# A change to a kernel

A Trainium2 kernel in raw Bass. Each change is traced through the code before it is run; then its result is given, and at the end why.

## The inputs

The reference program's inputs, by name, type and shape:

~~~text
x: float32 [32, 128, 512]
itok_B_0_7: int32 [32]
itok_B_0_8: int32 [32]
condB_tauraws: float32 [32]
cond_256: float32 [32, 128]
condB_bn2: float32 [32]
cond_1024: float32 [32, 512]
condB_zX: float32 [32]
condB_zY: float32 [32]
condB_zR: float32 [32]
L0_cond_weight: float32 [8, 512, 512]
L0_cond_bias: float32 [8, 512]
L1_cond_W1: float32 [10, 512, 128]
L1_cond_b1: float32 [10, 128]
L1_cond_W2: float32 [10, 128, 512]
L1_cond_b2: float32 [10, 512]
L1_cond_gamma: float32 [10, 512]
L1_cond_beta: float32 [10, 512]
L2_cond_tau_ctx: float32 []
L2_cond_Wg: float32 [512, 1024]
L2_cond_bg: float32 [512]
L2_cond_Wn1: float32 [128, 512]
L2_cond_bn1: float32 [128]
L2_cond_Wsoma: float32 [512, 512]
L2_cond_bsoma: float32 [512]
L2_cond_Wtemp: float32 [512, 512]
L2_cond_btemp: float32 [512]
L2_cond_Wout: float32 [512, 512]
L2_cond_gamma: float32 [512]
L2_cond_beta: float32 [512]
~~~

## The kernel

This version passes the check below. Parts that the changes do not touch are left out, as marked.

~~~python
import concourse.bass as bass
from concourse import mybir
from contextlib import ExitStack
def cond_resid_kernel(nc, x, xt, subject, language, tau, wn2, bn2, blend, zx, zy, zr, l0_w, l0_b,
                      l1_w1, l1_b1, l1_w2, l1_b2, l1_gamma, l1_beta, tau_ctx, wg, cols, wn1,
                      wsoma, wtemp, wout, l2_gamma, l2_beta, out):
    f32, f32r, bf16, i32 = mybir.dt.float32, mybir.dt.float32r, mybir.dt.bfloat16, mybir.dt.int32
    ALU, ACT, AX = mybir.AluOpType, mybir.ActivationFunctionType, mybir.AxisListType
    P = 128
    NB, T, C = x.shape
    NP = NB // 2
    NS = l0_w.shape[0]
    NL, _, H1 = l1_w1.shape
    D = tau.shape[0]
    HN = wn1.shape[1]
    CC = C // P
    W2 = 2 * T
    Q = 8
    NK = T // Q
    KG = P // D
    NG = NK // KG
    QUAD = 32
# ... lines 23 to 27 left out
    with ExitStack() as ctx:
        def sb(name, shape, dt=f32):
            return ctx.enter_context(nc.sbuf_tensor(name, shape, dt))
        def sem(name):
            return ctx.enter_context(nc.semaphore(name))
        wg_r = sb("wg_r", [P, 2, 2 * CC, C], f32r)
        wsoma_r = sb("wsoma_r", [P, 2, CC, C], f32r)
        wn1_r = sb("wn1_r", [P, 2, CC, HN], f32r)
# ... lines 36 to 38 left out
        vj = sb("vj", [P, Q, C], f32r)
        w0_land = sb("w0_land", [P, CC // 2, C])
        w0_r = sb("w0_r", [P, 2, CC, C], f32r)
# ... lines 42 to 61 stand in the diff
        spread = sb("spread", [P, KG, Q])
        blend_n = sb("blend_n", [P, C])
        ctx_decay = sb("ctx_decay", [P, 2, T])
# ... lines 65 to 68 left out
        cols_t = sb("cols_t", [P, 3 * CC + 1])
        bg_c, bsoma_c, btemp_c, bn1_c = (cols_t[:, 0:CC], cols_t[:, CC:2 * CC], cols_t[:, 2 * CC:3 * CC],
                                         cols_t[:, 3 * CC:3 * CC + 1])
# ... lines 72 to 77 stand in the diff
        for name, width in (("u", NG * C), ("acc", CC * W2), ("soma", CC * W2), ("prod", 2 * C), ("nb", C), ("x3", C),
                            ("mix", 2 * P), ("mixt", P), ("mixi", P), ("h1T", W2), ("m", W2),
                            ("tg", 2 * W2), ("mn", 2 * D), ("small", 64), ("x2b", 4 * C),
# ... lines 81 to 103 left out
        xs = buf("xs").rearrange("p (r c) -> p r c", r=2)
        xT = buf("xT").rearrange("p (a t) -> p a t", a=CC)
        actT = buf("actT").rearrange("p (a t) -> p a t", a=CC)
        hT = buf("actT")[:, 0:T]
# ... lines 108 to 112 left out
        xh = sb("xh", [P, 2, CC, T], f32r)
# ... lines 114 to 121 left out
        def scratch(width, dt=f32):
            v = work[:, prep[0]:prep[0] + width]
            prep[0] += width
            assert prep[0] <= plan["small"][0]
# ... lines 126 to 148 stand in the diff
        h1T_ps, mt_ps = B_MOD[:, 0:W2], B_MOD[:, W2:2 * W2]
        mn_ps = B_MOD[:, 0:W2].rearrange("p (r t) -> p r t", r=2)
        hT_ps = B_A1[:, 0:T]
        RING = bank[4:6]
        G_ROWS = bank[6:8]
        STATES = ((bank[4], bank[5], bank[6], bank[4]), (bank[5], bank[4], bank[7], bank[5]))
        SPREADS = bank[6:8]
        ident_ready = sem("ident_ready")
        raw_loaded = [sem(f"raw_loaded_{n}") for n in ("wg_ctx", "wg_x", "wsoma", "wtemp", "wout")]
        hi_made = sem("hi_made")
# ... lines 159 to 169 stand in the diff
        achain = sem("act_step_done")
        expo_ready = sem("expo_ready")
        raw_decay = sem("raw_decay")
        blend_turned = sem("blend_turned")
        blend_soft = sem("blend_soft")
        blend_back = sem("blend_back")
# ... lines 176 to 189 stand in the diff
            h1_done h1_ready mod_done mt_ready m_ready msh_ready ms_ready mn_turned mn_ready
            z2_done z2_summed wg_done tg_ready gT_ready g_turned ghi_ready glo_ready
# ... lines 192 to 195 left out
        S = {n: sem(n) for n in names}
        def live(p):
# ... lines 198 to 208 stand in the diff
            ADDS[n + 1] = ADDS[n] + (len(W_TILES[n // 2]) if n >= 2 else 0)
# ... lines 210 to 212 left out
        def _(sp):
# ... lines 214 to 220 stand in the diff
                    return bass.ds(sp.value_load(ids_sb[0:1, 0, b:b + 1], min_val=0, max_val=NS - 1), 1)
                def language_of(b):
                    return bass.ds(sp.value_load(ids_sb[0:1, 1, b:b + 1], min_val=0, max_val=NL - 1), 1)
                def load_w0(p, r, half):
# ... lines 225 to 228 left out
                    blocks = slice(half * P * CC // 2, (half + 1) * P * CC // 2)
# ... lines 230 to 236 left out
                def load_x(p, r):
                    b = 2 * p + r
                    if past(p, 1):
                        sp.wait_ge(S["x2b_ready"], b - 1)
                        sp.wait_ge(S["x2T_turned"], b - 1)
                    sp.dma_start(xs[:, r], x[b:b + 1].rearrange("a t c -> (a t) c")).then_inc(S[f"x_loaded_{r}"], 16)
                def load_w1(p, r):
                    b = 2 * p + r
# ... lines 245 to 250 stand in the diff
                        sp.wait_ge(S["l1_done"], b)
                    sp.dma_start(w2_t[:, :], l1_w2[language_of(b)].rearrange("l h c -> (l h) c")).then_inc(S["w2_loaded"], 16)
# ... lines 253 to 262 left out
                def store(p, r):
                    b = 2 * p + r
                    sp.wait_ge(S["fin_ready"], b + 1)
# ... lines 266 to 286 stand in the diff
                        load_xT(i + 3, 0)
# ... lines 288 to 292 left out
        def _(pool):
            g_ = nc.gpsimd
# ... lines 295 to 315 left out
            def mask_spread():
                pool.wait_ge(raw_decay, 2)
                g_.affine_select(out=spread[:, :, :], in_=spread[:, :, :], compare_op=ALU.is_ge, fill=0.0, base=0,
                                 pattern=[[-D, KG], [0, Q]], channel_multiplier=1).then_inc(pool_done, 1)
                pool.wait_ge(pool_done, n_done + 1)
# ... lines 321 to 347 stand in the diff
                at_ = 0
                for k_, j in enumerate(W_TILES[w]):
                    width = NK * (Q - j)
                    dst = acc_q[:, 2 * half:2 * half + 2, :, NK * j:T]
                    src = prod[:, n % 2, at_:at_ + 4 * width].rearrange("p (a r t) -> p a r t", a=2, r=2)
                    before = ADDS[n] + k_
# ... lines 354 to 380 left out
                g_.tensor_copy(zb[:, r], zt[:, b:b + 1, :].rearrange("p a z -> p (a z)")).then_inc(S["zb_set"], 1)
# ... lines 382 to 386 left out
                g_.tensor_tensor(mixt, neigh[:, :], zb[:, r, 1:2].to_broadcast([P, P]), ALU.mult).then_inc(S["mix_set"], 1)
                g_.tensor_tensor(mixi, ident[:, :], zb[:, r, 0:1].to_broadcast([P, P]), ALU.mult).then_inc(S["mix_set"], 1)
                pool.wait_ge(S["mix_set"], 3 * b + 2)
                g_.tensor_tensor(mix[:, r], mixt, mixi, ALU.add).then_inc(S["mix_set"], 1)
            def neighbours(p, r):
# ... lines 392 to 394 left out
                    pool.wait_ge(S["out_stored"], 16 * b)
# ... lines 396 to 419 stand in the diff
                    mix_rows(i, 1)
                    rstd(mv_c, rs_c, 2, i, 0)
                    neighbours(i, 0)
                if i == -2:
# ... lines 424 to 430 stand in the diff
# ... lines 431 to 448 left out
# ... lines 449 to 458 stand in the diff
                    act.dma_start(dst, src).then_inc(const_loaded, 16)
                one(cols_t[:, :], cols)
                one(bl_raw[0:D, :], blend)
# ... lines 462 to 464 left out
                for dst, src in ((lnat[:, D:D + 1], tau), (bn2_c[:, :], bn2)):
                    one(dst, src.partition_broadcast(KG).rearrange("k (d a) -> k d a", a=1))
# ... lines 467 to 474 stand in the diff
                for a in range(CC):
                    a_.activation(parts[:, 0, a], raw[:, n % 2, a], ACT.Copy, scale=factor).then_inc(hi_made, 1)
            def w0_hi(p, r, half):
                b = 2 * p + r
                act.wait_ge(S["w0_loaded"], 32 * b + 16 * half + 16)
                if 2 * p + r:
                    act.wait_ge(S["l0_done"], b)
                a_.activation(w0_r[:, 0, half * CC // 2:(half + 1) * CC // 2], w0_land[:, :, :], ACT.Copy).then_inc(S["w0hi_ready"], 1)
            def x_hi(p, r):
                b = 2 * p + r
                act.wait_ge(S["xT_loaded"], 16 * (b + 1))
                if 2 * p + r:
                    act.wait_ge(S["l0_done"], b)
                a_.activation(xh[:, 0], xT, ACT.Copy).then_inc(S["xhi_ready"], 1)
            def x1_turned(p, r):
                b = 2 * p + r
                act.wait_ge(S["x1T_turned"], b + 1)
                if 2 * p + r:
                    act.wait_ge(S["l1_done"], b)
                a_.activation(actT, B_A1[:, :].rearrange("p (a t) -> p a t", a=CC), ACT.Copy).then_inc(S["x1T_ready"], 1)
# ... lines 495 to 501 stand in the diff
                if past(p, 1) and r == 0:
                    act.wait_ge(S["soma_done"], CC * p)
                a_.activation(x2h[:, 0, :, r * T:(r + 1) * T], B_A1[:, :].rearrange("p (a t) -> p a t", a=CC), ACT.Copy).then_inc(S["x2hi_ready"], 1)
# ... lines 505 to 512 left out
            def mod_hidden(p):
                act.wait_ge(S["h1_done"], p + 1)
                a_.activation(h1T, h1T_ps, ACT.Gelu, bias=bn1_c).then_inc(S["h1_ready"], 1)
# ... lines 516 to 552 left out
            def tn_copy(p, r):
                b = 2 * p + r
                act.wait_ge(S["spread_done"], NG * (b + 1))
                if r == 0:
                    act.wait_ge(S["acc_ready"], N_ADD * (p + 1))
                a_.activation(tn[:, r], SPREADS[r][:, :], ACT.Copy).then_inc(S["tn_ready"], 1)
            def t_hi(p, r):
                b = 2 * p + r
                act.wait_ge(S["temp_ready"], b + 1)
                if r == 0 and past(p, 1):
                    act.wait_ge(S["out_done"], b)
                a_.activation(th[:, 0, :, r], temp_q[:, r], ACT.Copy).then_inc(S["thi_ready"], 1)
# ... lines 565 to 587 left out
            def exps():
# ... lines 589 to 594 left out
                a_.activation(alpha_ctx, lnat[:, D + 1:D + 2], ACT.Exp).then_inc(achain, 1)
            def mod_weights():
                act.wait_ge(wn1_loaded, 16)
# ... lines 598 to 629 stand in the diff
# ... lines 630 to 634 left out
                if live(i + 1):
# ... lines 636 to 638 left out
# ... lines 639 to 664 stand in the diff
                if live(i + 1):
                    soma_gelu(i + 1, 2)
                    soma_gelu(i + 1, 3)
# ... lines 668 to 677 stand in the diff
# ... lines 678 to 686 left out
# ... lines 687 to 693 stand in the diff
                done[0] += 1
                dve.wait_ge(dchain, done[0])
            def lo_parts(n):
                _, parts, factor = MATRICES[n]
                for a in range(CC):
                    dve.wait_ge(hi_made, CC * n + a + 1)
                    v_.scalar_tensor_tensor(parts[:, 1, a], raw[:, n % 2, a], factor, parts[:, 0, a].bitcast(f32),
                                            ALU.mult, ALU.subtract).then_inc(lo_made, 1)
            def w0_lo(p, r, half):
                b = 2 * p + r
# ... lines 704 to 730 stand in the diff
                link(v_.tensor_copy(zt[:, :, 1], zraw[:, 1]))
# ... lines 732 to 737 stand in the diff
                link(v_.tensor_scalar(btemp_c, btemp_c, 0.5, None, ALU.mult))
                link(v_.tensor_scalar(e_k[:, 1:2], e_p, NK - 1, None, ALU.bitwise_and))
                link(v_.tensor_copy(k_f, e_k[:, 1:2]))
# ... lines 741 to 748 left out
                link(v_.tensor_scalar(keep, decay[:, :, :], 0.0, None, ALU.is_ge))
                link(v_.tensor_scalar(decay[:, :, :], decay[:, :, :], 0.0, None, ALU.max))
                link(v_.tensor_tensor(decay[:, :, :], decay[:, :, :],
# ... lines 752 to 762 stand in the diff
                for r in range(KG):
                    v_.tensor_tensor(bl_rep[:, :, r], bl_t, bl_m.unsqueeze(2).to_broadcast([P, CC, D]), ALU.mult).then_inc(blend_soft, 1)
            def decays():
# ... lines 766 to 768 left out
                link(v_.tensor_tensor(decay[:, :, :], decay[:, :, :], keep, ALU.mult))
# ... lines 770 to 794 stand in the diff
                v_.bn_stats(st_a, xs[:, r]).then_inc(S["st1_ready"], 1)
# ... lines 796 to 838 left out
                v_.scalar_tensor_tensor(g_a, tg[:, a % 2], 1.0, g_a, ALU.add, ALU.mult).then_inc(S["gT_ready"], 1)
# ... lines 840 to 848 left out
            def state_weights_lo(p, r):
                dve.wait_ge(S["amathi_ready"], 2 * p + r + 1)
                v_.tensor_tensor(amath[:, 1], amat, amath[:, 0].bitcast(f32), ALU.subtract).then_inc(S["amatlo_ready"], 1)
            def g_lo(p, r):
# ... lines 853 to 860 stand in the diff
                    dve.wait_ge(S["acc_ready"], N_ADD * p + ADDS[n - 1])
                at_ = 0
                for j in W_TILES[w]:
                    width = NK * (Q - j)
                    src = RING[n % 2][:, at_:at_ + 4 * width].rearrange("p (a r t) -> p a r t", a=2, r=2)
                    if n < 2:
                        dst = acc_q[:, 2 * half:2 * half + 2]
                    else:
                        dst = prod[:, n % 2, at_:at_ + 4 * width].rearrange("p (a r t) -> p a r t", a=2, r=2)
                    ins = v_.tensor_tensor(dst, src, g_q[:, 2 * half:2 * half + 2, :, 0:width], ALU.mult)
# ... lines 871 to 878 left out
            def temporal(p, r):
                b = 2 * p + r
                dve.wait_ge(S["tn_turned"], b + 1)
                if r == 0:
                    dve.wait_ge(S["acc_ready"], N_ADD * (p + 1))
                v_.tensor_tensor(temp_q[:, r].rearrange("p a (q k) -> p a q k", q=Q),
                                 B_C[:, :].rearrange("p (a k q) -> p a q k", a=CC, q=Q),
                                 acc_q[:, :, r].rearrange("p a (q k) -> p a q k", q=Q), ALU.add).then_inc(S["temp_ready"], 1)
# ... lines 887 to 915 left out
            def final_sum(p, r):
# ... lines 917 to 920 left out
                v_.scalar_tensor_tensor(nb, nb, zb[:, r, 2:3], B_C[:, :], ALU.mult, ALU.add).then_inc(S["lap_ready"], 1)
            def final(p, r):
                b = 2 * p + r
# ... lines 924 to 959 stand in the diff
# ... lines 960 to 986 left out
                if live(i + 1):
# ... lines 988 to 1002 stand in the diff
# ... lines 1003 to 1016 left out
                if live(i + 1):
# ... lines 1018 to 1027 stand in the diff
                if live(i + 1):
                    chunk_terms(i + 1, 3)
                if live(i + 2):
# ... lines 1031 to 1042 stand in the diff
                    chunk_terms(i + 1, 5)
# ... lines 1044 to 1056 left out
                if live(i + 1):
# ... lines 1058 to 1064 left out
                    blend_state(i + 1, 1, 0)
# ... lines 1066 to 1071 stand in the diff
        def _(pe):
            mm = nc.tensor.matmul
            def turn(dst, src):
                for a in range(CC):
                    ins = nc.tensor.transpose(dst[:, a * P:(a + 1) * P], src[:, a * P:(a + 1) * P], ident[:, :])
                return ins
            def rows_times(dst, act, weight, blocks, start, stop):
                for a in blocks:
                    for x_part, w_part in ((0, 0), (0, 1), (1, 0)):
                        ins = mm(dst, act[:, x_part, a], weight[:, w_part, a],
                                 start=(start and a == 0 and x_part + w_part == 0), stop=(stop and a == CC - 1 and x_part == 1))
                return ins
            def cols_times(dst, weight, act, first_block, o, onto=False):
                for a in range(CC):
                    for w_part, x_part in ((0, 0), (0, 1), (1, 0)):
                        ins = mm(dst, weight[:, w_part, first_block + a, o * P:(o + 1) * P], act[:, x_part, a],
# ... lines 1088 to 1091 left out
            def l0(p, r, blocks):
                b = 2 * p + r
                if blocks[0] == 0:
# ... lines 1095 to 1107 stand in the diff
                b = 2 * p + r
                pe.wait_ge(S["x1_ready"], b + 1)
                if r:
                    pe.wait_ge(S["x1T_ready"], b)
                elif past(p, 1):
                    pe.wait_ge(S["x2T_ready"], b)
# ... lines 1114 to 1132 stand in the diff
                if r:
# ... lines 1134 to 1137 left out
            def mod_hidden(p):
                pe.wait_ge(S["x2hi_ready"], 2 * p + 2)
                pe.wait_ge(S["x2lo_ready"], 2 * p + 2)
                if past(p, 1):
                    pe.wait_ge(S["mn_ready"], p)
                cols_times(h1T_ps, wn1_r, x2h, 0, 0).then_inc(S["h1_done"], 1)
# ... lines 1144 to 1239 left out
            def blend_rows():
                pe.wait_ge(blend_soft, KG)
                for a in range(CC):
                    ins = nc.tensor.transpose(bank[7][:, a * P:(a + 1) * P], bl_rep[:, a].rearrange("p r d -> p (r d)"), ident[:, :])
                ins.then_inc(blend_back, 1)
            FRONT, BACK = (0, 1), (2, 3)
            for i in STEPS:
                if live(i + 2):
                    l0(i + 2, 0, FRONT)
                    l0(i + 2, 0, BACK)
# ... lines 1250 to 1259 stand in the diff
                    tn_turn(i, 1)
# ... lines 1261 to 1285 stand in the diff
                    laplacian(i, 0)
# ... lines 1287 to 1290 left out
                if live(i + 1):
                    gate_x(i + 1, 2)
# ... lines 1293 to 1303 stand in the diff
# ... lines 1304 to 1326 left out
                if live(i + 1):
                    state(i + 1, 0, 0)
# ... lines 1329 to 1334 stand in the diff
                    state(i + 1, 1, 2)
# ... lines 1336 to 1363 left out
    shape = arrays["in_x"].shape
# ... lines 1365 to 1368 left out
~~~

## The check

Each version is built for the chip and then run in the instruction-level simulator with its race detector on. The run must end, and the outputs must be finite and agree with the reference within bounds. A version can fail by a data race, a semaphore race, a deadlock, NaN or inf, wrong values, a read of memory that it has not written, or a refusal by the build. The simulator fills memory that was never written with NaN and refuses most reads of bytes that still belong to an earlier tile. The race detector takes semaphore waits and drains, with what follows from them, as order. Queue order serves between TensorE's matmuls and transposes, except in the row-tile case below; on another engine it does not order a compute instruction's write after an earlier compute instruction's read, whatever the distance. It also counts as data races, when nothing orders them, two engines on one PSUM bank and 32-partition quadrant, reads included; two matmuls from different row tiles of one tiling mode into one bank and quadrant; and two Pool instructions in which different Q7 cores both read or both write the same 16 partitions, the cores being counted from each operand's start partition. A wait on an engine's compute instruction covers its earlier compute instructions. Most reads of SBUF or PSUM bytes last written under another tensor's name are refused, padding included.

## Change 1, to the kernel above

~~~diff
--- before.py
+++ after.py
@@ -42,20 +42,8 @@
         w1_t = sb("w1_t", [P, CC, H1])
         w2_t = sb("w2_t", [P, C])
         gamma_t = sb("gamma_t", [P, C])
-        PART_ROW = (0, 2 * QUAD, 3 * QUAD)
-        TB = {}
-        n_table = 0
-        for name, width in (("b0", C), ("b2", C), ("b1", H1)):
-            TB[name] = (n_table, width)
-            n_table += width
-        tables = sb("tables", [P, n_table], bf16)
-        def table(name):
-            o, w = TB[name]
-            return tables[:, o:o + w]
-        subj_hot = sb("subj_hot", [P, NB], bf16)
-        lang_hot = sb("lang_hot", [P, NB], bf16)
-        subj_rows = sb("subj_rows", [P, 2, T], bf16)
-        lang_rows = sb("lang_rows", [P, 2, T], bf16)
+        b0_t = sb("b0_t", [P, C])
+        b1_t = sb("b1_t", [P, 2])
         ident = sb("ident", [P, P])
         neigh = sb("neigh", [P, P])
         decay = sb("decay", [P, NK, D])
@@ -72,6 +60,7 @@
         bn2_c = sb("bn2_c", [P, 1])
         lo_rows = sb("lo_rows", [P, 1])
         scal = sb("scal", [P, 2])
+        b2_t = b0_t
         ids_sb = sb("ids_sb", [1, 2, NB], i32)
         n_work = 0
         plan = {}
@@ -126,23 +115,19 @@
             return v.bitcast(dt) if dt is not f32 else v
         raw = scratch(2 * CC * C).rearrange("p (s a c) -> p s a c", s=2, a=CC)
         early = scratch(2 * C)
-        table_raw = scratch(n_table)
         lnat, lnat2 = scratch(D + 2), scratch(D + 2)
         zraw = scratch(3 * NB).rearrange("p (z b) -> p z b", z=3)
-        idr = scratch(2 * NB, i32).rearrange("p (z b) -> p z b", z=2)
-        idf = scratch(2 * NB).rearrange("p (z b) -> p z b", z=2)
         wn1_raw, wn2_raw = scratch(CC * HN).rearrange("p (a h) -> p a h", a=CC), scratch(D)
         e_decay = early[:, 0:C].bitcast(i32).rearrange("p (k d) -> p k d", k=NK)
         keep = early[:, 0:C].rearrange("p (k d) -> p k d", k=NK)
         bl_raw = early[:, C:2 * C]
-        vtmp = early.rearrange("p (s c) -> p s c", s=2)
         e_spread = scratch(Q * KG, i32).rearrange("p (k q) -> p k q", q=Q)
         e_spread_f = scratch(Q * KG).rearrange("p (k q) -> p k q", q=Q)
         e_j, e_p, e_k = scratch(Q, i32), scratch(1, i32), scratch(2, i32)
         e_j_f, p_f, k_f, t_f, alpha_j, alpha_ctx = scratch(Q), scratch(1), scratch(1), scratch(1), scratch(Q), scratch(1)
         bl_m = scratch(CC)
         bl_t = scratch(CC * D).rearrange("p (a d) -> p a d", a=CC)
-        bl_rep = table_raw[:, 0:CC * KG * D].rearrange("p (a r d) -> p a r d", a=CC, r=KG)
+        bl_rep = scratch(CC * KG * D).rearrange("p (a r d) -> p a r d", a=CC, r=KG)
         bank = [ctx.enter_context(nc.psum_tensor(f"bank{i}", [P, C], f32)) for i in range(8)]
         B_A2, B_A1, B_MOD, B_C = bank[0:4]
         GATES = bank[4:8]
@@ -159,11 +144,10 @@
         lo_made = sem("lo_made")
         wn1_loaded = sem("wn1_loaded")
         wn_made = sem("wn_made")
+        wn_lo_made = sem("wn_lo_made")
         const_loaded = sem("const_loaded")
         const2_loaded = sem("const2_loaded")
         ids_loaded = sem("ids_loaded")
-        rows_zeroed = sem("rows_zeroed")
-        rows_loaded = sem("rows_loaded")
         iota_ready = sem("iota_ready")
         pool_done = sem("pool_done")
         dchain = sem("dve_step_done")
@@ -176,14 +160,11 @@
         blend_shift = sem("blend_shift")
         blend_exp = sem("blend_exp")
         blend_copied = sem("blend_copied")
-        vj_full = sem("vj_full")
         vj_hi = sem("vj_hi")
         vj_lo = sem("vj_lo")
-        tables_ready = sem("tables_ready")
-        hot_ready = sem("hot_ready")
         zt_ready = sem("zt_ready")
         names = """x_loaded_0 x_loaded_1 xT_loaded w0_loaded w1_loaded w2_loaded gamma_loaded beta_loaded out_stored
-            subj_set lang_set zb_set mix_set
+            b0_loaded b1_loaded b2_loaded xb0_ready xb2_ready zb_set mix_set
             xhi_ready xlo_ready w0hi_ready w0lo_ready l0_done x1_ready x1T_turned x1T_ready h_done h_ready
             l1_done y_ready st1_ready mv1_ready ve1_ready rs1_ready t1_ready xb_ready x2_ready
             x2T_turned x2hi_ready x2lo_ready x2T_ready x2b_ready
@@ -198,11 +179,11 @@
             return 0 <= p < NP
         def past(p, n):
             return p >= n
-        STEPS = range(-4, NP + 2)
+        STEPS = range(-3, NP + 2)
         MATRICES = [(wg[C:2 * C], wg_r[:, :, CC:2 * CC], 1.0), (wg[0:C], wg_r[:, :, 0:CC], 1.0),
                     (wsoma, wsoma_r, 1.0), (wtemp, wtemp_r, 1.0), (wout, wout_r, 0.5)]
         N_CONST = 9
-        N_CONST2 = 5
+        N_CONST2 = 3
         N_POOL = 4 + 4 + 2
         ADDS = [0] * (NT + 1)
         for n in range(NT):
@@ -214,7 +195,7 @@
             with nc.allow_non_contiguous_dma(reason="small constant rows and columns"):
                 sp.dma_start(ids_sb[0:1, 0, :], subject.rearrange("(a b) -> a b", a=1)).then_inc(ids_loaded, 16)
                 sp.dma_start(ids_sb[0:1, 1, :], language.rearrange("(a b) -> a b", a=1)).then_inc(ids_loaded, 16)
-                for dst, src in ((idr[:, 0], subject), (idr[:, 1], language), (zraw[:, 0], zx), (zraw[:, 1], zy), (zraw[:, 2], zr)):
+                for dst, src in ((zraw[:, 0], zx), (zraw[:, 1], zy), (zraw[:, 2], zr)):
                     sp.dma_start(dst, src.partition_broadcast(P)).then_inc(const2_loaded, 16)
                 sp.wait_ge(ids_loaded, 2 * 16)
                 def subject_of(b):
@@ -245,6 +226,20 @@
                     if b:
                         sp.wait_ge(S["h_done"], b)
                     sp.dma_start(w1_t[:, :, :], l1_w1[language_of(b)].rearrange("l (a p) h -> p (l a) h", p=P)).then_inc(S["w1_loaded"], 16)
+                def load_b0(p, r):
+                    b = 2 * p + r
+                    if b:
+                        sp.wait_ge(S["y_ready"], b)
+                    sp.dma_start(b0_t[:, :], l0_b[subject_of(b)].rearrange("l c -> (l c)").partition_broadcast(P)).then_inc(S["b0_loaded"], 16)
+                def load_b1(p, r):
+                    b = 2 * p + r
+                    if b:
+                        sp.wait_ge(S["h_ready"], b)
+                    sp.dma_start(b1_t[:, r:r + 1], l1_b1[language_of(b)].rearrange("l (h a) -> (l h) a", a=1)).then_inc(S["b1_loaded"], 16)
+                def load_b2(p, r):
+                    b = 2 * p + r
+                    sp.wait_ge(S["xb0_ready"], b + 1)
+                    sp.dma_start(b2_t[:, :], l1_b2[language_of(b)].rearrange("l c -> (l c)").partition_broadcast(P)).then_inc(S["b2_loaded"], 16)
                 def load_w2(p, r):
                     b = 2 * p + r
                     if b:
@@ -266,21 +261,27 @@
                     sp.dma_start(out[b:b + 1].rearrange("a t c -> (a t) c"), fin).then_inc(S["out_stored"], 16)
                 for i in STEPS:
                     if live(i + 2):
+                        load_b0(i + 2, 0)
                         load_x(i + 2, 0)
+                        load_b1(i + 2, 0)
                         load_w1(i + 2, 0)
                         load_w2(i + 2, 0)
                         load_gamma(i + 2, 0)
+                        load_b2(i + 2, 0)
                         load_beta(i + 2, 0)
                         load_w0(i + 2, 1, 0)
                         load_xT(i + 2, 1)
+                        load_b0(i + 2, 1)
                         load_x(i + 2, 1)
                     if live(i - 1):
                         store(i - 1, 1)
                     if live(i + 2):
                         load_w0(i + 2, 1, 1)
+                        load_b1(i + 2, 1)
                         load_w1(i + 2, 1)
                         load_w2(i + 2, 1)
                         load_gamma(i + 2, 1)
+                        load_b2(i + 2, 1)
                         load_beta(i + 2, 1)
                     if live(i + 3):
                         load_w0(i + 3, 0, 0)
@@ -321,27 +322,22 @@
                 g_.affine_select(out=spread[:, :, :], in_=spread[:, :, :], compare_op=ALU.is_ge, fill=0.0, base=D - 1,
                                  pattern=[[D, KG], [0, Q]], channel_multiplier=-1).then_inc(pool_done, 1)
                 pool.wait_ge(pool_done, n_done + 2)
-            def vj_lo_parts():
-                for j in range(Q):
-                    pool.wait_ge(vj_hi, j + 1)
-                    g_.tensor_tensor(vj[P // 2:P, j], vtmp[P // 2:P, j % 2], vj[P // 2:P, j].bitcast(f32), ALU.subtract).then_inc(vj_lo, 1)
-                pool.wait_ge(vj_lo, Q)
             def x_lo(p, r):
                 b = 2 * p + r
                 pool.wait_ge(S["xhi_ready"], b + 1)
                 if 2 * p + r:
                     pool.wait_ge(S["l0_done"], b)
                 g_.tensor_tensor(xh[:, 1], xT, xh[:, 0].bitcast(f32), ALU.subtract).then_inc(S["xlo_ready"], 1)
-            def subject_row(p, r):
-                b = 2 * p + r
-                if past(p, 1):
-                    pool.wait_ge(S["l1_done"], b - 1)
-                g_.tensor_copy(subj_rows[:, r], subj_hot[:, b:b + 1].to_broadcast([P, T])).then_inc(S["subj_set"], 1)
-            def language_row(p, r):
-                b = 2 * p + r
-                if past(p, 1):
-                    pool.wait_ge(S["l1_done"], b - 1)
-                g_.tensor_copy(lang_rows[:, r], lang_hot[:, b:b + 1].to_broadcast([P, T])).then_inc(S["lang_set"], 1)
+            def x_plus_b0(p, r):
+                b = 2 * p + r
+                pool.wait_ge(S["b0_loaded"], 16 * (b + 1))
+                pool.wait_ge(S[f"x_loaded_{r}"], 16 * (p + 1))
+                g_.tensor_tensor(xs[:, r], xs[:, r], b0_t[:, :], ALU.add).then_inc(S["xb0_ready"], 1)
+            def x1_plus_b2(p, r):
+                b = 2 * p + r
+                pool.wait_ge(S["b2_loaded"], 16 * (b + 1))
+                pool.wait_ge(S["x1_ready"], b + 1)
+                g_.tensor_tensor(b2_t[:, :], b2_t[:, :], xs[:, r], ALU.add).then_inc(S["xb2_ready"], 1)
             def add_terms(p, n):
                 pool.wait_ge(S["p_ready"], NT * p + n + 1)
                 w, half = n // 2, n % 2
@@ -396,24 +392,18 @@
                 g_.tensor_tensor(nb[:, 1:C - 1], x3[:, 0:C - 2], x3[:, 2:C], ALU.add).then_inc(S["nb_ready"], 1)
                 g_.tensor_tensor(nb[:, 0:C:C - 1], x3[:, 1:C - 1:C - 3], x3[:, 1:C - 1:C - 3], ALU.add).then_inc(S["nbe_ready"], 1)
             for i in STEPS:
-                if i == -2:
-                    pool.wait_ge(hot_ready, 2)
-                if live(i + 2):
-                    subject_row(i + 2, 0)
-                    language_row(i + 2, 0)
-                    subject_row(i + 2, 1)
-                    language_row(i + 2, 1)
+                if live(i + 2):
+                    x_plus_b0(i + 2, 0)
                     x_lo(i + 2, 1)
                     x_plus_beta(i + 2, 0)
+                    x1_plus_b2(i + 2, 0)
                 if i == 0:
                     pool.wait_ge(zt_ready, 1)
                 if live(i):
                     row_factors(i, 0)
                     mix_rows(i, 0)
-                if i == -2:
-                    mask_spread()
-                    vj_lo_parts()
-                if live(i + 2):
+                if live(i + 2):
+                    x_plus_b0(i + 2, 1)
                     rstd(mv_a, rs_a, 1, i + 2, 0)
                 if live(i):
                     row_factors(i, 1)
@@ -424,7 +414,11 @@
                     pool.wait_ge(const_loaded, N_CONST * 16)
                 if live(i + 2):
                     x2_plus_beta(i + 2, 0)
+                if i == -2:
+                    mask_spread()
+                if live(i + 2):
                     x_plus_beta(i + 2, 1)
+                    x1_plus_b2(i + 2, 1)
                 if live(i + 3):
                     x_lo(i + 3, 0)
                 if live(i):
@@ -449,10 +443,6 @@
         def _(act):
             a_ = nc.scalar
             with nc.allow_non_contiguous_dma(reason="small constant rows"):
-                act.wait_ge(rows_zeroed, 1)
-                for name, src in (("b0", l0_b), ("b1", l1_b1), ("b2", l1_b2)):
-                    o, w = TB[name]
-                    act.dma_start(table_raw[0:src.shape[0], o:o + w], src).then_inc(rows_loaded, 16)
                 def load_matrix(n):
                     act.dma_start(raw[:, n % 2], MATRICES[n][0].rearrange("(a p) c -> p a c", p=P)).then_inc(raw_loaded[n], 16)
                 def one(dst, src):
@@ -467,8 +457,6 @@
                 one(gamma2[:, :], l2_gamma.partition_broadcast(P))
                 one(beta2[:, :], l2_beta.partition_broadcast(P))
                 act.dma_start(wn1_raw, wn1.rearrange("(a p) h -> p a h", p=P)).then_inc(wn1_loaded, 16)
-                load_matrix(0)
-                load_matrix(1)
             def hi_parts(n):
                 act.wait_ge(raw_loaded[n], 16)
                 _, parts, factor = MATRICES[n]
@@ -495,7 +483,8 @@
             def relu(p, r):
                 b = 2 * p + r
                 act.wait_ge(S["h_done"], b + 1)
-                a_.activation(hT, hT_ps, ACT.Relu).then_inc(S["h_ready"], 1)
+                act.wait_ge(S["b1_loaded"], 16 * (b + 1))
+                a_.activation(hT, hT_ps, ACT.Relu, bias=b1_t[:, r:r + 1]).then_inc(S["h_ready"], 1)
             def x2_hi(p, r):
                 b = 2 * p + r
                 act.wait_ge(S["x2T_turned"], b + 1)
@@ -598,32 +587,40 @@
                 a_.activation(wn1_r[:, 0], wn1_raw, ACT.Copy).then_inc(wn_made, 1)
                 a_.activation(wn2_t[:, :].rearrange("p (r d) -> p r d", r=KG), wn2_raw.unsqueeze(1).to_broadcast([P, KG, D]), ACT.Copy).then_inc(wn_made, 1)
             def vj_hi_parts(distances):
+                act.wait_ge(blend_copied, 1)
                 for j in distances:
-                    act.wait_ge(vj_full, j + 1)
-                    a_.activation(vj[:, j], vtmp[:, j % 2], ACT.Copy).then_inc(vj_hi, 1)
+                    a_.activation(vj[:, j], blend_n[:, :], ACT.Copy, scale=alpha_j[:, j:j + 1]).then_inc(vj_hi, 1)
             def next_matrix(n):
                 act.wait_ge(lo_made, CC * (n - 1))
                 act.dma_start(raw[:, n % 2], MATRICES[n][0].rearrange("(a p) c -> p a c", p=P)).then_inc(raw_loaded[n], 16)
             for i in STEPS:
+                if live(i + 2):
+                    x_hi(i + 2, 1)
+                    w0_hi(i + 2, 1, 0)
+                if live(i):
+                    t_hi(i, 0)
+                    tn_copy(i, 1)
+                if live(i + 1):
+                    mod_hidden(i + 1)
                 if i == -2:
+                    load_matrix(1)
                     exps()
                     mod_weights()
-                if live(i + 2):
-                    x_hi(i + 2, 1)
-                    w0_hi(i + 2, 1, 0)
-                if live(i):
-                    t_hi(i, 0)
-                    tn_copy(i, 1)
-                if live(i + 1):
-                    mod_hidden(i + 1)
                 if i == -1:
-                    hi_parts(4)
+                    next_matrix(3)
+                    hi_parts(2)
                 if live(i + 2):
                     x1_turned(i + 2, 0)
                 if live(i):
                     t_hi(i, 1)
+                if i == -1:
+                    next_matrix(4)
+                    hi_parts(3)
                 if live(i + 2):
                     relu(i + 2, 0)
+                if i == -2:
+                    hi_parts(0)
+                if live(i + 2):
                     w0_hi(i + 2, 1, 1)
                 if live(i):
                     gate_tanh(i, 0)
@@ -639,26 +636,30 @@
                     mod_rows(i + 1)
                 if live(i):
                     square(i, 0)
-                if i == -2:
-                    hi_parts(0)
-                    vj_hi_parts(range(0, 4))
-                    next_matrix(2)
-                    hi_parts(1)
-                    vj_hi_parts(range(4, Q))
-                    next_matrix(3)
                 if live(i + 3):
                     x_hi(i + 3, 0)
+                if i == -2:
+                    hi_parts(1)
+                    next_matrix(2)
+                    vj_hi_parts(range(Q))
+                if i == -1:
+                    hi_parts(4)
+                if live(i + 3):
                     w0_hi(i + 3, 0, 0)
                 if live(i + 1):
                     wg_tanh(i + 1, 2)
                     wg_tanh(i + 1, 3)
                     amat_hi(i + 1, 0)
+                if i == -1:
+                    act.wait_ge(lo_made, 4 * CC)
+                if live(i + 1):
                     soma_gelu(i + 1, 0)
                     soma_gelu(i + 1, 1)
                 if live(i + 2):
                     x1_turned(i + 2, 1)
                     relu(i + 2, 1)
                 if i == -3:
+                    load_matrix(0)
                     logs()
                 if live(i + 3):
                     w0_hi(i + 3, 0, 1)
@@ -668,10 +669,6 @@
                     g_hi(i + 1, 0)
                 if live(i):
                     square(i, 1)
-                if i == -2:
-                    hi_parts(2)
-                    next_matrix(4)
-                    hi_parts(3)
                 if live(i + 2):
                     x2_hi(i + 2, 0)
                 if live(i + 1):
@@ -687,7 +684,6 @@
         @block.vector
         def _(dve):
             v_ = nc.vector
-            v_.memset(table_raw[0:QUAD, :], 0.0).then_inc(rows_zeroed, 1)
             done = [0]
             def link(ins):
                 ins.then_inc(dchain, 1)
@@ -704,27 +700,11 @@
                 dve.wait_ge(S["w0hi_ready"], 2 * b + half + 1)
                 blocks = slice(half * CC // 2, (half + 1) * CC // 2)
                 v_.tensor_tensor(w0_r[:, 1, blocks], w0_land[:, :, :], w0_r[:, 0, blocks].bitcast(f32), ALU.subtract).then_inc(S["w0lo_ready"], 1)
-            def bias_tables():
+            def low_rows():
                 for r in range(KG):
                     link(v_.memset(lo_rows[r * D:(r + 1) * D, :], float(r % 2)))
-                link(v_.memset(tables[QUAD:2 * QUAD, :], 0.0))
-                dve.wait_ge(rows_loaded, 3 * 16)
-                for part in range(3):
-                    rows = slice(PART_ROW[part], PART_ROW[part] + QUAD)
-                    if part:
-                        before = slice(PART_ROW[part - 1], PART_ROW[part - 1] + QUAD)
-                        link(v_.tensor_tensor(table_raw[rows, :], table_raw[before, :], tables[before, :], ALU.subtract))
-                    ins = v_.tensor_copy(tables[rows, :], table_raw[rows, :])
-                    link(ins)
-            def one_hots():
+            def lap_factors():
                 dve.wait_ge(const2_loaded, N_CONST2 * 16)
-                dve.wait_ge(iota_ready, 4)
-                link(v_.tensor_copy(idf, idr))
-                link(v_.tensor_scalar(e_k[:, 0:1], e_p, QUAD - 1, None, ALU.bitwise_and))
-                link(v_.tensor_copy(p_f, e_k[:, 0:1]))
-                v_.tensor_scalar(subj_hot[:, :], idf[:, 0], p_f, None, ALU.is_equal).then_inc(hot_ready, 1)
-                v_.tensor_scalar(lang_hot[:, :], idf[:, 1], p_f, None, ALU.is_equal).then_inc(hot_ready, 1)
-            def lap_factors():
                 link(v_.tensor_scalar(zt[:, :, 0], zraw[:, 2], 1.0, None, ALU.add))
                 link(v_.scalar_tensor_tensor(zt[:, :, 0], zraw[:, 0], -2.0, zt[:, :, 0], ALU.mult, ALU.add))
                 link(v_.scalar_tensor_tensor(zt[:, :, 0], zraw[:, 1], -2.0, zt[:, :, 0], ALU.mult, ALU.add))
@@ -732,6 +712,7 @@
                 link(v_.tensor_copy(zt[:, :, 2], zraw[:, 0]))
                 v_.tensor_scalar(zt[:, :, 3], zraw[:, 2], -1.0, None, ALU.mult).then_inc(zt_ready, 1)
             def exponents():
+                dve.wait_ge(iota_ready, 4)
                 dve.wait_ge(const_loaded, N_CONST * 16)
                 link(v_.tensor_scalar(bn2_c[:, :], bn2_c[:, :], 0.5, None, ALU.mult))
                 link(v_.tensor_scalar(bg_c, bg_c, 0.5, None, ALU.mult))
@@ -752,11 +733,12 @@
                                       lnat[:, 0:D].unsqueeze(1).to_broadcast([P, NK, D]), ALU.mult))
                 link(v_.tensor_copy(e_spread_f, e_spread))
                 v_.tensor_copy(e_j_f, e_j).then_inc(expo_ready, 1)
-            def blend_softmax():
+            def blend_shifted():
                 dve.wait_ge(blend_turned, 1)
                 bl_ps = bank[6][:, 0:CC * D].rearrange("p (a d) -> p a d", a=CC)
                 link(v_.tensor_reduce(out=bl_m, in_=bl_ps, op=ALU.max, axis=AX.X))
                 v_.tensor_tensor(bl_t, bl_ps, bl_m.unsqueeze(2).to_broadcast([P, CC, D]), ALU.subtract).then_inc(blend_shift, 1)
+            def blend_softmax():
                 dve.wait_ge(blend_exp, 1)
                 link(v_.tensor_reduce(out=bl_m, in_=bl_t, op=ALU.add, axis=AX.X))
                 link(v_.reciprocal(bl_m, bl_m))
@@ -770,25 +752,28 @@
                 link(v_.tensor_scalar(ctx_decay[:, :, :], ctx_decay[:, :, :], alpha_ctx, None, ALU.mult))
                 link(v_.memset(ctx_decay[:, :, 0:1], 0.0))
                 dve.wait_ge(blend_back, 1)
-                link(v_.tensor_copy(blend_n[:, :], bank[7][:, :]))
+                v_.tensor_copy(blend_n[:, :], bank[7][:, :]).then_inc(blend_copied, 1)
+                dve.wait_ge(blend_copied, 1)
             def mod_weights():
                 dve.wait_ge(wn_made, 1)
-                link(v_.tensor_tensor(wn1_r[:, 1], wn1_raw, wn1_r[:, 0].bitcast(f32), ALU.subtract))
-            def vj_parts(distances):
+                v_.tensor_tensor(wn1_r[:, 1], wn1_raw, wn1_r[:, 0].bitcast(f32), ALU.subtract).then_inc(wn_lo_made, 1)
+            def vj_lo_parts(distances):
+                lows = slice(P // 2, P)
                 for j in distances:
-                    if j >= 2:
-                        dve.wait_ge(vj_lo, j - 1)
-                    v_.tensor_scalar(vtmp[:, j % 2], blend_n[:, :], alpha_j[:, j:j + 1], None, ALU.mult).then_inc(vj_full, 1)
+                    dve.wait_ge(vj_hi, j + 1)
+                    v_.scalar_tensor_tensor(vj[lows, j], blend_n[lows, :], alpha_j[lows, j:j + 1], vj[lows, j].bitcast(f32),
+                                            ALU.mult, ALU.subtract).then_inc(vj_lo, 1)
             def x1_row(p, r):
                 b = 2 * p + r
                 dve.wait_ge(S["l0_done"], b + 1)
-                dve.wait_ge(S[f"x_loaded_{r}"], 16 * (p + 1))
+                dve.wait_ge(S["xb0_ready"], b + 1)
                 v_.tensor_tensor(xs[:, r], B_A2[:, :], xs[:, r], ALU.add).then_inc(S["x1_ready"], 1)
             def y_row(p, r):
                 b = 2 * p + r
                 dve.wait_ge(S["l1_done"], b + 1)
                 dve.wait_ge(S["xb_ready"], b + 1)
-                v_.tensor_tensor(xs[:, r], B_A2[:, :], xs[:, r], ALU.add).then_inc(S["y_ready"], 1)
+                dve.wait_ge(S["xb2_ready"], b + 1)
+                v_.tensor_tensor(xs[:, r], B_A2[:, :], b2_t[:, :], ALU.add).then_inc(S["y_ready"], 1)
             def y_stats(p, r):
                 b = 2 * p + r
                 dve.wait_ge(S["y_ready"], b + 1)
@@ -853,8 +838,10 @@
                 dve.wait_ge(S["ghi_ready"], 2 * p + r + 1)
                 v_.tensor_tensor(gh[:, 1], G_ROWS[r][:, :], gh[:, 0].bitcast(f32), ALU.subtract).then_inc(S["glo_ready"], 1)
             def chunk_terms(p, n):
+                w, half = n // 2, n % 2
+                if n < 2:
+                    dve.wait_ge(S["gT_ready"], CC * p + 2 * half + 2)
                 dve.wait_ge(S["w_done"], NT * p + n + 1)
-                w, half = n // 2, n % 2
                 if 2 <= n < 4 and past(p, 1):
                     dve.wait_ge(S["sghi_ready"], 2 * p)
                 if n >= 4:
@@ -924,36 +911,30 @@
                 dve.wait_ge(S["lap_ready"], b + 1)
                 dve.wait_ge(S["sq_ready"], b + 1)
                 v_.scalar_tensor_tensor(fin, sq, zb[:, r, 3:4], nb, ALU.mult, ALU.add).then_inc(S["fin_ready"], 1)
-            bias_tables()
-            one_hots()
+            low_rows()
             for i in STEPS:
+                if live(i + 2):
+                    x1_row(i + 2, 0)
+                if live(i):
+                    temporal(i, 0)
                 if i == -2:
-                    lap_factors()
                     blend_softmax()
+                    mod_weights()
                 if i == -1:
-                    lo_parts(4)
-                if live(i + 2):
-                    x1_row(i + 2, 0)
-                if live(i):
-                    temporal(i, 0)
+                    lo_parts(2)
                 if live(i + 2):
                     w0_lo(i + 2, 1, 0)
                 if live(i):
                     temporal_lo(i, 0)
                     temporal(i, 1)
                     temporal_lo(i, 1)
+                if live(i + 2):
+                    y_row(i + 2, 0)
+                    y_stats(i + 2, 0)
                 if i == -2:
                     decays()
-                    mod_weights()
-                    vj_parts(range(0, 2))
-                if live(i + 2):
-                    y_row(i + 2, 0)
-                    y_stats(i + 2, 0)
+                if live(i + 2):
                     w0_lo(i + 2, 1, 1)
-                if i == -2:
-                    lo_parts(0)
-                    vj_parts(range(2, Q))
-                if live(i + 2):
                     y_aggregate(i + 2, 0)
                 if live(i):
                     soma_gate(i, 0)
@@ -988,15 +969,20 @@
                     mod_scaled(i + 1)
                     mod_on_lo_rows(i + 1)
                     mod_split(i + 1)
+                if i == -1:
+                    lo_parts(3)
+                if live(i + 1):
                     gated(i + 1, 0)
                     gated(i + 1, 1)
                 if live(i):
                     final_sum(i, 0)
                     final(i, 0)
                 if i == -2:
-                    lo_parts(1)
+                    lo_parts(0)
                 if live(i + 2):
                     x1_row(i + 2, 1)
+                if i == -1:
+                    lo_parts(4)
                 if live(i + 3):
                     w0_lo(i + 3, 0, 0)
                 if live(i + 1):
@@ -1018,10 +1004,14 @@
                     chunk_terms(i + 1, 1)
                 if i == -3:
                     exponents()
+                    blend_shifted()
                 if live(i + 3):
                     w0_lo(i + 3, 0, 1)
                 if live(i + 1):
                     chunk_terms(i + 1, 2)
+                if i == -2:
+                    lap_factors()
+                    lo_parts(1)
                 if live(i + 2):
                     y_row(i + 2, 1)
                     y_stats(i + 2, 1)
@@ -1031,12 +1021,6 @@
                     y_aggregate(i + 2, 1)
                 if live(i + 1):
                     chunk_terms(i + 1, 4)
-                if i == -2:
-                    lo_parts(2)
-                    lo_parts(3)
-                    dve.wait_ge(pool_done, N_POOL)
-                    dve.wait_ge(vj_lo, Q)
-                    dve.wait_ge(wn_made, 2)
                 if live(i + 2):
                     centred(i + 2, 1)
                 if live(i + 1):
@@ -1066,6 +1050,8 @@
                     blend_state(i + 1, 1, 1)
                     blend_state(i + 1, 1, 2)
                     blend_state(i + 1, 1, 3)
+                if i == -2:
+                    vj_lo_parts(range(Q))
                 if live(i + 2):
                     x2_lo(i + 2, 1)
         @block.tensor
@@ -1095,13 +1081,11 @@
                     pe.wait_ge(S["xhi_ready"], b + 1)
                     pe.wait_ge(S["xlo_ready"], b + 1)
                     pe.wait_ge(S["w0lo_ready"], 2 * b + 1)
-                    pe.wait_ge(S["subj_set"], b + 1)
                     if 2 * p + r:
                         pe.wait_ge(S["y_ready"], b)
-                    mm(B_A2[:, :], subj_rows[:, r], table("b0"), start=True, stop=False)
                 else:
                     pe.wait_ge(S["w0lo_ready"], 2 * b + 2)
-                ins = rows_times(B_A2[:, :], xh, w0_r, blocks, False, True)
+                ins = rows_times(B_A2[:, :], xh, w0_r, blocks, True, True)
                 if blocks[-1] == CC - 1:
                     ins.then_inc(S["l0_done"], 1)
             def x1_turn(p, r):
@@ -1114,19 +1098,16 @@
                 turn(B_A1, xs[:, r]).then_inc(S["x1T_turned"], 1)
             def hidden(p, r):
                 b = 2 * p + r
-                pe.wait_ge(S["lang_set"], b + 1)
                 pe.wait_ge(S["x1T_ready"], b + 1)
-                mm(hT_ps, table("b1"), lang_rows[:, r], start=True, stop=False)
                 pe.wait_ge(S["w1_loaded"], 16 * (b + 1))
                 for a in range(CC):
-                    ins = mm(hT_ps, w1_t[:, a], actT[:, a], start=False, stop=(a == CC - 1))
+                    ins = mm(hT_ps, w1_t[:, a], actT[:, a], start=(a == 0), stop=(a == CC - 1))
                 ins.then_inc(S["h_done"], 1)
             def adapter(p, r):
                 b = 2 * p + r
-                mm(B_A2[:, :], lang_rows[:, r], table("b2"), start=True, stop=False)
                 pe.wait_ge(S["h_ready"], b + 1)
                 pe.wait_ge(S["w2_loaded"], 16 * (b + 1))
-                mm(B_A2[:, :], hT, w2_t[:, :], start=False, stop=True).then_inc(S["l1_done"], 1)
+                mm(B_A2[:, :], hT, w2_t[:, :], start=True, stop=True).then_inc(S["l1_done"], 1)
             def x2_turn(p, r):
                 b = 2 * p + r
                 pe.wait_ge(S["x2_ready"], b + 1)
@@ -1250,10 +1231,11 @@
                 if live(i):
                     tn_turn(i, 0)
                     spread_states(i, 1)
+                if i == -1:
+                    pe.wait_ge(wn_made, 2)
+                    pe.wait_ge(wn_lo_made, 1)
                 if live(i + 1):
                     mod_hidden(i + 1)
-                if i == -2:
-                    blend_rows()
                 if live(i + 2):
                     x1_turn(i + 2, 0)
                 if live(i):
@@ -1261,25 +1243,34 @@
                 if live(i + 2):
                     hidden(i + 2, 0)
                     adapter(i + 2, 0)
+                if i == 0:
+                    pe.wait_ge(lo_made, 4 * CC)
                 if live(i):
                     gate_part(i, 0)
                     gate_part(i, 1)
                     gate_part(i, 2)
                     gate_part(i, 3)
+                if i == -1:
+                    pe.wait_ge(lo_made, CC)
                 if live(i + 1):
                     gate_ctx(i + 1, 0)
                     gate_ctx(i + 1, 1)
                 if i == 0:
-                    pe.wait_ge(lo_made, CC * len(MATRICES))
+                    pe.wait_ge(lo_made, 5 * CC)
                 if live(i):
                     project(i, 0)
                 if live(i + 1):
                     gate_ctx(i + 1, 2)
                     gate_ctx(i + 1, 3)
+                if i == -2:
+                    blend_rows()
                 if live(i + 2):
                     l0(i + 2, 1, FRONT)
                 if live(i + 1):
                     mod(i + 1)
+                if i == -1:
+                    pe.wait_ge(lo_made, 2 * CC)
+                if live(i + 1):
                     gate_x(i + 1, 0)
                     gate_x(i + 1, 1)
                 if live(i):
@@ -1293,11 +1284,15 @@
                     gate_x(i + 1, 3)
                 if live(i):
                     project(i, 1)
+                if i == -1:
+                    pe.wait_ge(lo_made, 3 * CC)
                 if live(i + 1):
                     soma_part(i + 1, 0)
                     soma_part(i + 1, 1)
                 if live(i + 2):
                     x1_turn(i + 2, 1)
+                if i == -1:
+                    pe.wait_ge(vj_lo, Q)
                 if live(i + 1):
                     chunk_weights(i + 1, 0)
                     chunk_weights(i + 1, 1)
@@ -1329,6 +1324,9 @@
                     state(i + 1, 0, 1)
                     state(i + 1, 0, 2)
                     state(i + 1, 0, 3)
+                if i == -1:
+                    pe.wait_ge(pool_done, N_POOL)
+                if live(i + 1):
                     spread_states(i + 1, 0)
                     state(i + 1, 1, 0)
                     state(i + 1, 1, 1)
~~~

### Trace

1. The diff in order.
   - Bias tables and one-hot rows go; `b0_t`, `b1_t` and the alias `b2_t = b0_t` come.
   - Scratch loses `table_raw`, `idr`, `idf` and `vtmp`; `bl_rep` gets its own range.
   - Semaphores: `wn_lo_made` and `b0/b1/b2_loaded`, `xb0_ready`, `xb2_ready` come; the hot, row and `vj_full` ones go.
   - `STEPS` starts at -3; `N_CONST2` becomes 3.
   - SP gains `load_b0`, `load_b1`, `load_b2`.
   - Pool gains `x_plus_b0` and `x1_plus_b2`, loses its `vj` work, and `mask_spread` moves later.
   - ACT: `relu` gets a bias, `vj_hi` reads `blend_n` with a pointer scale, and matrix loads spread over steps -3 to -1.
   - DVE: the same spreading, `vj_lo_parts`, and a `gT_ready` wait in `chunk_terms`.
   - PE: bias matmuls go, start flags move, and waits on `lo_made`, `vj_lo`, `wn_made` and `pool_done` come.

2. Can `b0_t` be overwritten while in use? For b=0, `load_b0` has no wait; `x_plus_b0` waits `b0_loaded` 16; `load_b2` waits `xb0_ready` 1; `x1_plus_b2` waits `b2_loaded` 16 and `x1_ready` 1; `y_row` waits `xb2_ready` 1. For b=1, `load_b0` waits `y_ready` 1, which follows the last read. The same chain holds for any b. Each of `b0_loaded` and `b2_loaded` has one DMA in flight, as the Trainium skill asks on its DMA page.

3. Values of the bias path. x+b0 goes into `xs`, then `x1_row` adds B_A2 to give x1. `x1_plus_b2` makes x1+b2, and `y_row` adds B_A2 to that and writes `xs`. Before that write it waits `xb_ready`, `xb2_ready` and `l1_done`; the last follows `x1_turn`. The dropped `x_loaded` wait of `x1_row` is carried by Pool's wait on it before `xb0_ready`.

4. `b1_t[:, r]` holds one value per hidden row, and `hT_ps` has hidden rows on partitions, so the bias axis matches. `load_b1` for b=1 waits `h_ready` 1; for b=2 it waits 2, so column 0 has been read by relu 0. `relu` waits 16*(b+1). That closes.

5. Start flags. `l0` FRONT is `(0, 1)`: start is true only at a=0 with parts (0,0); BACK never has a=0. `hidden` starts at a=0 and `adapter` with its only matmul. Per the Trainium skill's PSUM page a first matmul with start resets the bits, and each of these three groups has one. B_A2 has been read before `adapter` writes, through `x1_turn`'s `x1_ready` wait and `x1T_ready`.

6. Does the longer SP queue make a cycle? At i=-2, SP issues `load_b2(0,0)`, which needs Pool's first instruction of the step. `load_xT(0,1)` comes after it, and Pool's `x_lo(0,1)` needs it; Pool has already passed `x_plus_b0(0,0)`. `load_b0(0,1)` needs y of b=0, whose w1, w2, b2 and beta loads are all issued before it. The second `load_b2` waits on Pool's second `x_plus_b0`, which stands early. In a middle step, `store(i-1,1)` now sits behind y of (i+2,0). The printed wait on `out_stored` is `neighbours(i,0)`, after `x_plus_b0(i+2,1)`, and y needs neither.

7. Prologue across engines at -2. ACT: `exps`, `mod_weights`, relu, `hi_parts(0)`, `hi_parts(1)`, `next_matrix(2)`, `vj_hi`. DVE: `x1_row`, `blend_softmax`, `y_row`, `decays`, `lo_parts(0)`. PE: adapter, `blend_rows`, `l0(0,1)`. `decays` needs `blend_back`, and PE gets there without needing `decays`. `next_matrix(2)` waits `lo_made` 4 from `lo_parts(0)`, whose `hi_made` 4 comes earlier on ACT. `vj_hi` waits `blend_copied`, already issued by `decays`. `blend_shifted` at -3 waits `blend_turned`; its PE producer is not printed. `mask_spread` now follows `rstd`; whether the unseen head of `decays` waits for it is not shown, though the old code had its `N_POOL` wait elsewhere.

8. Raw slots by count. Matrices 0, 2, 4 use slot 0 and 1, 3 slot 1. `next_matrix(2)` waits 4, (3) waits 8, (4) waits 12, each the lo parts of the slot's last user. PE waits CC, 2*CC, 3*CC before ctx, x and soma use at -1, and 4*CC, 5*CC at 0. These match `MATRICES` order.

9. Scratch shares `work` with loop buffers, and pair 0 now runs at -1 while matrices 2 to 4 are split. With C=512, and scratch taken to start at the first planned buffer (its setup is unprinted), slot 0 covers `u`, and slot 1 covers `acc` and `soma`.
   - `soma_gelu`: ACT waits `lo_made` 4*CC, so `lo_parts(3)` is done.
   - `acc`: `chunk_terms` with n<2 waits `gT_ready` 2, then 4, from `gated`, placed after `lo_parts(3)`; a wait covers earlier DVE reads.
   - `u`: `blend_state` follows the state matmuls. One of their DVE operand producers, `state_weights_lo`, waits on `amat_hi`, which ACT issues after `hi_parts(4)`. The exact placement and waits are unprinted, so this closes only in likelihood.
   - `prod` covers `early`, whose last users precede `blend_copied`.

10. `vj`: `alpha_j` is written by ACT in `exps`. ACT's own later read is ordered through DVE, provided `decays` waits for `achain`; it reads `alpha_ctx`, the last of that chain. DVE `vj_lo_parts` waits `vj_hi` j+1, and every operand starts at partition 64, so one quadrant. A `[P,1]` pointer scale is legal on ACT. PE waits `vj_lo` 8 before `chunk_weights` at -1. `blend_n` is copied from bank 7 before `gate_ctx` overwrites it, by PE's `lo_made` CC wait.

11. Scratch against Pool at i=0: `nb`, `x3` and `mix` lie over `zraw`, `wn1_raw`, `bl_rep` and `alpha_j`. `zt_ready` covers DVE through `lap_factors`, which follows `blend_back`. The later `alpha_j` reads precede the `p_ready` increments that Pool awaits in `add_terms` at -1.

12. Forecast. No printed line leaves an access open. The riskiest new access is the write of `acc` over raw slot 1, closed by `dve.wait_ge(S["gT_ready"], CC * p + 2 * half + 2)`. What stays doubtful is unprinted: the `u` overlay and the prologue waits. A pass is expected.

Verdict before the run: it passes the check (chance of passing: 72 in 100).

### Result

The version passed the check.

## Why change 1 passed

A near version deadlocked:

~~~text
DeadlockException: Deadlock detected!
simulate(): machine quiescent with 22 timeline(s) still parked — deadlock:
  core 0 I-11725: parked on SemWait { wait: SyncWait { sync_type: semaphore, id: 150, ant_name: Some("x1_ready"), wait_mode: sem_ge_imm, wait_value: Some(1), wait_reg: None }, receive_overhead_ns: 29 }
  core 0 I-164: parked on SemWait { wait: SyncWait { sync_type: semaphore, id: 141, ant_name: Some("xb0_ready"), wait_mode: sem_ge_imm, wait_value: Some(1), wait_reg: None }, receive_overhead_ns: 0 }
[cut]
~~~

From that version to this one:

~~~diff
--- before.py
+++ after.py
@@ -394,6 +394,6 @@
             for i in STEPS:
                 if live(i + 2):
+                    x_plus_b0(i + 2, 0)
                     x_lo(i + 2, 1)
-                    x_plus_b0(i + 2, 0)
                     x_plus_beta(i + 2, 0)
                     x1_plus_b2(i + 2, 0)
@@ -404,4 +404,5 @@
                     mix_rows(i, 0)
                 if live(i + 2):
+                    x_plus_b0(i + 2, 1)
                     rstd(mv_a, rs_a, 1, i + 2, 0)
                 if live(i):
@@ -414,5 +415,4 @@
                 if live(i + 2):
                     x2_plus_beta(i + 2, 0)
-                    x_plus_b0(i + 2, 1)
                 if i == -2:
                     mask_spread()
@@ -595,7 +595,4 @@
                 act.dma_start(raw[:, n % 2], MATRICES[n][0].rearrange("(a p) c -> p a c", p=P)).then_inc(raw_loaded[n], 16)
             for i in STEPS:
-                if i == -1:
-                    next_matrix(4)
-                    hi_parts(3)
                 if live(i + 2):
                     x_hi(i + 2, 1)
@@ -617,4 +614,7 @@
                 if live(i):
                     t_hi(i, 1)
+                if i == -1:
+                    next_matrix(4)
+                    hi_parts(3)
                 if live(i + 2):
                     relu(i + 2, 0)
~~~

The change puts waits in the queues that can close a loop. SP issues `load_b2(i + 2, 0)` before `load_xT(i + 2, 1)`, and `load_b2` waits `S["xb0_ready"]`. At i=-2 Pool must therefore reach `x_plus_b0(i + 2, 0)` before `x_lo(i + 2, 1)`, which waits `S["xhi_ready"]` 2; ACT's `x_hi(0, 1)` gives that only after `S["xT_loaded"]` 32. The order `x_plus_b0(i + 2, 0)`, then `x_lo(i + 2, 1)`, keeps it open.

The near version swaps them. SP then waits `xb0_ready` 1, Pool waits `xhi_ready` 2, ACT waits `xT_loaded` 32, and that load stands behind SP's wait. The message fits: I-164 waits `xb0_ready` 1 (likely `load_b2` or DVE's `x1_row`), and I-11725 waits `x1_ready` 1 (likely PE's `x1_turn`).

The near version holds a second cycle, which its run did not reach, since ACT was parked at i=-2: at the top of i=-1, `next_matrix(4)` waits `lo_made` CC*3, which needs `hi_parts(2)`, issued later on the same ACT queue. Here it follows `hi_parts(2)`.

The deciding rule comes from the code: a wait whose producer stands behind it, through the queues, never ends.

The trace in hindsight. Step 6 decided it: "Pool has already passed `x_plus_b0(0,0)`" is the exact order that the near version breaks. Step 8's count also holds: `next_matrix(4)` waits CC*3, 12 for CC=4, met by `lo_parts(2)`. It did not ask where that wait stands on ACT relative to `hi_parts(2)`, the near version's second cycle. None of the steps fails. Steps 7, 9 and 10 leaned on left-out lines: the producer of `blend_turned`, the head of `decays`, the start of the `work` overlay and the `u` writes. The pass settles these for the simulator; it does not settle them for the chip.

To carry over. When a change adds a wait to a queue that also issues later loads, check that the awaited producer does not stand behind an instruction needing one of those loads, and that each wait on an engine follows the instructions on it that its count depends on.
